# A change to a kernel

A Trainium2 kernel in raw Bass. Each change is traced through the code before it is run; then its result is given, and at the end why.

## The inputs

The reference program's inputs, by name, type and shape:

~~~text
x: float32 [32, 112, 256]
ctx_1024: float32 [32, 375, 256]
L0_attn_norm_w: float32 [256]
L0_attn_norm_b: float32 [256]
L0_attn_qkv_w: float32 [768, 256]
L0_attn_qkv_b: float32 [768]
L0_attn_proj_w: float32 [256, 256]
L0_attn_proj_b: float32 [256]
L0_xattn_w_cq: float32 [256]
L0_xattn_b_cq: float32 []
L0_xattn_w_c: float32 [256]
L0_xattn_b_c: float32 []
L0_xattn_w_q: float32 [256]
L0_xattn_b_q: float32 []
L0_xattn_W_l: float32 [256, 1024]
L0_xattn_b_l: float32 [256]
L0_ffn_gate_w: float32 [8, 256]
L0_ffn_correction_bias: float32 [8]
L0_ffn_Wg: float32 [8, 256, 128]
L0_ffn_Wu: float32 [8, 256, 128]
L0_ffn_Wd: float32 [8, 128, 256]
L0_ffn_Wg_s: float32 [256, 128]
L0_ffn_Wu_s: float32 [256, 128]
L0_ffn_Wd_s: float32 [128, 256]
~~~

## The kernel

This version passes the check below. Parts that the changes do not touch are left out, as marked.

~~~python
from contextlib import ExitStack
import numpy as np
import concourse.bass as bass
from concourse import mybir
F32 = mybir.dt.float32
F32R = mybir.dt.float32r
ALU = mybir.AluOpType
ACT = mybir.ActivationFunctionType
AX = mybir.AxisListType.X
P = 128
STREAMS = 4
LN_EPS = 1e-5
# ... lines 13 to 17 left out
def is_first(g):
    return isinstance(g, int) and g == 0
def f32(ap):
    return ap.bitcast(F32)
def decoder_layer(nc, x, ctx, ctx_t, norm_w, norm_b, qkv_wt, qk_b, v_b, proj_wt, proj_b, w_cq, b_cq, w_c, b_c,
                  w_q, b_q, wl_t, b_l, gate_t, corr, wg, wu, wd, wg_s, wu_s, wd_s, ident_in, tri8_in,
                  tri4_in, diag_in, out):
    B, L, D = x.shape
    S = ctx.shape[1]
    KB = D // P
    I = wg.shape[2]
    G = STREAMS
# ... lines 30 to 33 left out
    TOK = G * L
# ... lines 35 to 43 left out
        pe.matmul(dst, a_lo, b_hi, start=first, stop=False, **kw)
        pe.matmul(dst, a_hi, b_lo, start=False, stop=False, **kw)
        return pe.matmul(dst, a_hi, b_hi, start=False, stop=last, **kw)
    outer = ExitStack()
    with outer:
        bank = [outer.enter_context(nc.psum_tensor(f"bank{n}", [P, 512], F32)) for n in range(8)]
        ident = outer.enter_context(nc.sbuf_tensor("ident", [P, P], F32))
        held = outer.enter_context(nc.sbuf_tensor("held", [P, 1 + STREAMS], F32))
        x2_st = outer.enter_context(nc.semaphore("x2_stored"))
        def osb(name, shape, dt=F32):
            return outer.enter_context(nc.sbuf_tensor(name, shape, dt))
        def osem(name):
            return outer.enter_context(nc.semaphore(name))
# ... lines 57 to 129 left out
        def copy_logits(act, g):
            act.wait_ge(lg_mm, g + 1)
            act.activation(lgt[:, :], h_bank[0][0:2 * NEXP, :], ACT.Copy).then_inc(lgt_ok, 1)
        with ExitStack() as c1:
            def sb(name, shape, dt=F32):
                return c1.enter_context(nc.sbuf_tensor(name, shape, dt))
            def sem(name):
                return c1.enter_context(nc.semaphore(name))
# ... lines 138 to 143 stand in the diff
            wqkv_f = ctxf[:, 2:4, :, :].rearrange("p g b d -> p (g b d)").rearrange("p (k n) -> p k n", k=KB)
            wl_f = tmp_all[:, :, :].rearrange("p g (k n) -> p (g k) n", n=D)
            wqkv_hi, wqkv_lo = sb("wqkv_hi", [P, KB, 3 * D], F32R), sb("wqkv_lo", [P, KB, 3 * D], F32R)
            wp_hi, wp_lo = sb("wp_hi", [P, KB, D], F32R), sb("wp_lo", [P, KB, D], F32R)
            wl_hi, wl_lo = sb("wl_hi", [P, 4 * KB, D], F32R), sb("wl_lo", [P, 4 * KB, D], F32R)
# ... lines 149 to 154 stand in the diff
            b3, b_sum = sb("b3", [L, 3]), sb("b_sum", [L, 1])
            diag = sb("diag", [L, G, G])
            mhalf, eps, one, mone, pheld = (sb(n, [L, G]) for n in ("mhalf", "eps", "one", "mone", "pheld"))
            xt = sb("xt", [L, G, D])
            st1, mv1 = sb("st1", [L, G, 6]), sb("mv1", [L, G, 2])
            ln1 = sb("ln1", [L, 10, G])
            hh, res = h3[0:L, :, :], x2n[0:L, :, :]
            h_hi, h_lo = h3_hi0[:, :, 0:TOK], h3_lo0[:, :, 0:TOK]
            v_hi, v_lo = (v[:, :].rearrange("p (k t) -> p k t", k=KB) for v in (shared_hi, shared_lo))
            op_hi = [sb(f"op_hi{j}", [P, 512], F32R) for j in range(G)]
            op_lo = [sb(f"op_lo{j}", [P, 512], F32R) for j in range(G)]
            tmp = [tmp_all[:, j, :] for j in range(G)]
            smx, ssum, sinv = sb("smx", [P, G, 2]), sb("ssum", [P, G, 2]), sb("sinv", [P, G, 2])
# ... lines 168 to 170 left out
            cwc, rdot = sb("cwc", [L, D]), sb("rdot", [L, G])
# ... lines 172 to 179 left out
            smx2, ssum2, sinv2 = sb("smx2", [L, G]), sb("ssum2", [L, G]), sb("sinv2", [L, G])
            m4 = sb("m4", [L, G])
# ... lines 182 to 188 left out
            x4 = ctw
            x4_hi, x4_lo = cw_hi, cw_lo
            w_in, wpl_in, late_in, x_in = sem("qkv_weights_in"), sem("proj_and_l_weights_in"), sem("constants_in"), sem("x_in")
# ... lines 192 to 195 left out
            bias_mm, bias_ok = sem("bias_product"), sem("bias_ready")
            consts = sem("constants_set")
# ... lines 198 to 204 stand in the diff
            g_mm, g_hi_ok, g_lo_ok = sem("probs_proj_product"), sem("probs_proj_hi"), sem("probs_proj_lo")
            ao_mm, x1_ok, st2_ok, mv2_ok = sem("attention_out"), sem("x1_ready"), sem("ln2_stats"), sem("ln2_moments")
            r2a_ok, r2_ok, c_ok, x1b_ok = sem("ln2_var_eps"), sem("ln2_rstd"), sem("c_ready"), sem("x1_biased")
            rdot_ok = sem("row_term_ready")
# ... lines 209 to 211 left out
            s_mm, smx2_ok, exp2_ok, sinv2_ok = sem("similarity"), sem("sim_max"), sem("sim_exp"), sem("sim_inv_sum")
            m4_ok = sem("row_max_ready")
            t_a, a_hi_ok, a_lo_ok = sem("a_transposed"), sem("a_hi_ready"), sem("a_lo_ready")
            c2q_mm, c2q_ok, x3_ok = sem("c2q_product"), sem("c2q_copied"), sem("c_c2q_ready")
            t_x, x_hi_ok, x_lo_ok = sem("x23_transposed"), sem("x23_hi_ready"), sem("x23_lo_ready")
            t_m, mneg_ok, mexp_ok, minv_ok, mrow_ok = sem("m_transposed"), sem("m_max"), sem("m_exp"), sem("m_inv_sum"), sem("b_att_rows")
            t_b, b4_ok, bm_ok, q2c_mm, q2cr_ok = sem("b_att_transposed"), sem("b_att_columns"), sem("b_att_masked"), sem("q2c_product"), sem("q2c_rows")
            t_q, q2c_ok, x4_ok, x4_hi_ok, x4_lo_ok = sem("q2c_transposed"), sem("q2c_ready"), sem("x4_ready"), sem("x4_hi_ready"), sem("x4_lo_ready")
# ... lines 220 to 226 left out
            LN1_STEPS = 10
            block = c1.enter_context(nc.Block())
            @block.sync
            def _(sp):
# ... lines 231 to 283 left out
                for half, w in enumerate((wg_s, wu_s)):
                    sp.dma_start(gate_up_weights(shared_f)[:, half, :, :], w.rearrange("(k p) n -> p k n", p=P)).then_inc(shared_in, 16)
                sp.dma_start(shared_f[:, GU:GU + D], wd_s).then_inc(shared_in, 16)
                sp.wait_ge(x1_ok, G * NGRP)
                sp.wait_ge(x2_st, 16 * (NGRP - 1))
                load_norm(sp, 0)
# ... lines 290 to 302 stand in the diff
                for half in range(KB):
                    for k in range(KB):
                        last = pe.matmul(v_bank[1][:, half:half + 1], wqkv_f[:, k, 2 * D + half * P:2 * D + (half + 1) * P],
# ... lines 306 to 309 left out
                def z_q2c(g, q):
                    if q == 0:
                        pe.wait_ge(x4_lo_ok, g + 1)
                    for j in (2 * q, 2 * q + 1):
                        for k in range(KB):
                            last = mm3(pe, z_of(j), x4_hi[:, j, k, :], x4_lo[:, j, k, :], wl_hi[:, 3 * KB + k, :],
                                       wl_lo[:, 3 * KB + k, :], False, k == KB - 1, skip_group_check=True)
                    last.then_inc(z_mm, 1)
                def group(i, last_group):
# ... lines 319 to 328 stand in the diff
                        for half in range(KB):
                            q = slice(half * P, (half + 1) * P)
                            last = mm3(pe, bank[j][:, half * D:(half + 1) * D], op_hi[j][0:L, q], op_lo[j][0:L, q],
                                       op_hi[j][0:L, D:2 * D], op_lo[j][0:L, D:2 * D], True, True)
                        last.then_inc(sc_mm, 1)
                    def v_product(half):
                        pe.wait_ge(h_lo_ok, ev[G - 1])
                        n = slice(2 * D + half * P, 2 * D + (half + 1) * P)
# ... lines 337 to 350 left out
                    def attention_out(j):
                        if j == 0:
                            pe.wait_ge(v_lo_ok, KB * (i + 1))
                        pe.wait_ge(g_lo_ok, ev[j])
                        t = slice(j * L, (j + 1) * L)
                        for k in range(KB):
                            n = slice(k * D, (k + 1) * D)
                            last = mm3(pe, bank[j][0:L, 0:D], v_hi[:, k, t], v_lo[:, k, t], op_hi[j][:, n], op_lo[j][:, n],
                                       k == 0, k == KB - 1)
                        last.then_inc(ao_mm, 1)
# ... lines 361 to 372 left out
                    def similarity(j):
# ... lines 374 to 379 left out
                        last.then_inc(s_mm, 1)
                    qk_product(0)
                    qk_product(1)
                    qk_product(2)
                    qk_product(3)
                    scores(0)
# ... lines 386 to 404 stand in the diff
                    turn_c(3)
# ... lines 406 to 418 left out
                    pe.wait_ge(m4_ok, G * (i + 1))
                    pe.transpose(m_bank[0:G, 0:L], m4[:, :], ident[0:L, 0:L]).then_inc(t_m, 1)
                    for j in range(G):
                        pe.wait_ge(a_lo_ok, ev[j])
                        for b in range(NSB):
                            t = slice(b * L, (b + 1) * L)
# ... lines 425 to 430 stand in the diff
                        pe.wait_ge(x3_ok, ev[j])
                        for k in range(2 * KB):
                            last = pe.transpose(bank[j][:, k * L:(k + 1) * L], tmp[j][0:L, k * P:(k + 1) * P], ident[0:L, 0:L])
                        last.then_inc(t_x, 1)
                        if j == 0:
                            pe.transpose(m_bank[0:L, P:P + G], mrow[:, :], ident[0:G, 0:G]).then_inc(t_b, 1)
# ... lines 437 to 445 left out
                    def z_c2q(j):
# ... lines 447 to 449 left out
                        for k in range(2 * KB):
                            t = slice(k * L, (k + 1) * L)
                            mm3(pe, z_of(j), op_hi[j][:, t], op_lo[j][:, t], wl_hi[:, KB + k, :], wl_lo[:, KB + k, :], False, False,
                                skip_group_check=True)
                            if j == 0 and k == 0:
                                for h in range(KB):
                                    last = pe.transpose(m_bank[:, h * G:(h + 1) * G], q2c_row[:, h * P:(h + 1) * P], ident[0:G, 0:G])
# ... lines 457 to 466 stand in the diff
                        z_q2c(i, 0)
                        z_q2c(i, 1)
                    if last_group:
# ... lines 470 to 475 stand in the diff
                    group(i, False)
                group(NGRP - 1, True)
            @block.scalar
            def _(act):
                def residual(g):
                    act.wait_ge(x_in, 16 * (g + 1))
                    act.wait_ge(ln1_step, LN1_STEPS * (g + 1))
                    if not is_first(g):
                        act.wait_ge(x1_ok, G * g)
                    for j in range(G):
                        act.activation(res[:, j, :], xt[:, j, :], ACT.Identity, bias=ln1[:, 9, j:j + 1],
                                       scale=ln1[:, 7, j:j + 1]).then_inc(res0_ok, 1)
                def context_hi(i, j):
                    act.wait_ge(cx_in[j], 32 * (i + 1))
                    act.activation(ctxt_hi[:, j, :, 0:S], ctxtf[:, j, :, :], ACT.Copy)
                    act.activation(ctx_hi[:, j, :, :], ctxf[0:SB, j, :, :], ACT.Copy).then_inc(cx_hi_ok, 1)
# ... lines 492 to 519 stand in the diff
                        act.activation(v_hi[:, half, :], v_bank[half][:, 0:TOK], ACT.Identity,
                                       bias=v_bias[:, half:half + 1]).then_inc(v_hi_ok, 1)
                    def probs_proj_high(j):
                        act.wait_ge(g_mm, ev[j])
                        act.activation(op_hi[j][:, :], bank[j][:, :], ACT.Copy).then_inc(g_hi_ok, 1)
                    def c_high(j):
                        act.wait_ge(t_c, ev[j])
                        tc = bank[j][:, 0:KB * L].rearrange("p (k t) -> p k t", k=KB)
                        act.activation(ct[:, j, :, :], tc, ACT.Copy).then_inc(ct_ok, 1)
                        act.activation(c_hi[:, j, :, :], tc, ACT.Copy).then_inc(c_hi_ok, 1)
# ... lines 530 to 561 stand in the diff
                    for j in range(G):
                        act.wait_ge(smx2_ok, ev[j])
                        act.activation(tmp[j][0:L, 0:S], bank[j][0:L, 0:S], ACT.Exp, bias=smx2[:, j:j + 1],
                                       accum_out=ssum2[:, j:j + 1]).then_inc(exp2_ok, 1)
                    for j in range(G):
                        act.wait_ge(t_a, ev[j])
                        act.activation(op_hi[j][0:SB, 0:NSB * L], bank[j][0:SB, 0:NSB * L], ACT.Copy).then_inc(a_hi_ok, 1)
                    act.wait_ge(mneg_ok, i + 1)
                    act.activation(mexp[:, :], m_bank[0:G, 0:L], ACT.Exp, bias=mneg[:, :], accum_out=msum[:, :]).then_inc(mexp_ok, 1)
                    for j in range(G):
# ... lines 572 to 582 stand in the diff
                    if last:
                        x4_high(i)
# ... lines 585 to 605 stand in the diff
                group(NGRP - 1, True)
            @block.gpsimd
            def _(pool):
                def ln1_scalars(g):
                    pool.wait_ge(mv1_ok, G * (g + 1))
                    if not is_first(g):
# ... lines 612 to 631 left out
                def residual_bias(g):
                    for j in range(G):
                        pool.wait_ge(res0_ok, G * g + j + 1)
                        pool.tensor_tensor(res[:, j, :], res[:, j, :], pb_wide[:, :], ALU.add).then_inc(res_ok, 1)
                def context_lo(i, j):
# ... lines 637 to 649 stand in the diff
                        pool.tensor_tensor(r2a[:, j:j + 1], mv2[:, j, 1:2], eps[:, j:j + 1], ALU.add).then_inc(r2a_ok, 1)
                        pool.wait_ge(r2a_ok, ev[j])
                        pool.tensor_tensor(r2[:, j:j + 1], r2a[:, j:j + 1], mhalf[:, j:j + 1], ALU.pow).then_inc(r2_ok, 1)
                    def c_weighted(j):
                        pool.wait_ge(ct_ok, ev[j])
                        pool.tensor_tensor(pheld[:, j:j + 1], one[:, 0:1], one[:, 0:1], ALU.add)
# ... lines 656 to 666 left out
                    for j in range(G):
                        pool.wait_ge(c_ok, ev[j])
                        if j == 0:
                            pool.wait_ge(x2_st, 16 * (i + 1))
# ... lines 671 to 697 stand in the diff
                        dve.bn_aggr(mv1[:, j, :], st1[:, j, :]).then_inc(mv1_ok, 1)
                def normalise_h(g):
                    dve.wait_ge(ln1_step, LN1_STEPS * (g + 1))
                    if not is_first(g):
                        dve.wait_ge(t_h, G * g)
# ... lines 703 to 722 stand in the diff
                        dve.wait_ge(sc_mm, ev[j])
                        dve.reduce_max(smx[:, j, :], bank[j][:, :].rearrange("p (h k) -> p h k", h=KB), AX, negate=True).then_inc(smx_ok, 1)
                    def inv_sum(j):
                        dve.wait_ge(exp_ok, ev[j])
                        dve.reciprocal(sinv[:, j, :], ssum[:, j, :]).then_inc(sinv_ok, 1)
                    def probs_low(j):
# ... lines 729 to 735 stand in the diff
                        dve.wait_ge(ao_mm, ev[j])
                        dve.tensor_tensor(x1[:, j, :], bank[j][0:L, 0:D], res[:, j, :], ALU.add).then_inc(x1_ok, 1)
                    def x1_stats(j):
                        dve.wait_ge(x1_ok, ev[j])
                        dve.bn_stats(st2[:, j, :], x1[:, j, :]).then_inc(st2_ok, 1)
                    def x1_moments(j):
                        dve.wait_ge(st2_ok, ev[j])
                        dve.tensor_copy(held[0:L, 1 + j:2 + j], mhalf[:, 0:1])
                        dve.bn_aggr(mv2[:, j, :], st2[:, j, :]).then_inc(mv2_ok, 1)
                    def c_rows(j):
                        dve.wait_ge(r2_ok, ev[j])
                        dve.wait_ge(mv2_ok, ev[j])
                        dve.tensor_scalar(c[:, j, :], x1[:, j, :], mv2[:, j, 0:1], r2[:, j:j + 1], ALU.subtract, ALU.mult).then_inc(c_ok, 1)
                    def v_low(half):
                        dve.wait_ge(v_hi_ok, KB * i + half + 1)
                        dve.scalar_tensor_tensor(v_lo[:, half, :], v_bank[half][:, 0:TOK], v_bias[:, half:half + 1],
                                                 f32(v_hi[:, half, :]), ALU.add, ALU.subtract).then_inc(v_lo_ok, 1)
                    def probs_proj_low(j):
                        dve.wait_ge(g_hi_ok, ev[j])
                        dve.tensor_tensor(op_lo[j][:, :], bank[j][:, :], f32(op_hi[j][:, :]), ALU.subtract).then_inc(g_lo_ok, 1)
                    def c_low(j):
                        dve.wait_ge(c_hi_ok, ev[j])
                        dve.tensor_tensor(c_lo[:, j, :, :], bank[j][:, 0:KB * L].rearrange("p (k t) -> p k t", k=KB),
                                          f32(c_hi[:, j, :, :]), ALU.subtract).then_inc(c_lo_ok, 1)
# ... lines 760 to 836 stand in the diff
                            dve.reduce_max(mneg[:, :], m_bank[0:G, 0:L], AX, negate=True).then_inc(mneg_ok, 1)
# ... lines 838 to 843 stand in the diff
                    dve.tensor_scalar(mrow[:, :], mexp[:, :], minv[:, 0:1], None, ALU.mult).then_inc(mrow_ok, 1)
                    for j in range(G):
                        dve.wait_ge(c2q_ok, ev[j])
# ... lines 847 to 860 stand in the diff
                                          ALU.subtract).then_inc(x_lo_ok, 1)
# ... lines 862 to 880 stand in the diff
                        x2_sum(i, 0)
                        x2_sum(i, 1)
# ... lines 883 to 890 left out
                dve.memset(held[:, 0:1], 0.0).then_inc(x2_ok, PAIRS)
# ... lines 892 to 898 stand in the diff
                dve.tensor_scalar(nwq[:, :], nw[:, :], ATT_SCALE, None, ALU.mult).then_inc(nwq_ok, 1)
                dve.wait_ge(nwq_ok, 1)
                normalise_h(0)
                dve.wait_ge(w_split, QKV_SPLITS // 2)
                for k in range(KB):
                    for n, scale in qkv_parts:
                        dve.scalar_tensor_tensor(wqkv_lo[:, k, n], wqkv_f[:, k, n], scale[:, k:k + 1], f32(wqkv_hi[:, k, n]),
                                                 ALU.mult, ALU.subtract).then_inc(w_split, 1)
                dve.wait_ge(bias_mm, 1)
                dve.tensor_tensor(qk_bias[:, :], m_bank[0:L, :], qk_bias0[:, :], ALU.add).then_inc(qk_bias_ok, 1)
# ... lines 909 to 916 stand in the diff
                dve.wait_ge(late_in, 16 * LATE_LOADS)
                dve.reduce_sum(b_sum[:, :], b3[:, :], AX).then_inc(b_sum_ok, 1)
# ... lines 919 to 922 left out
                dve.tensor_tensor(gate[:, :, NEXP:2 * NEXP], gate_f[:, :, :], f32(gate[:, :, 0:NEXP]), ALU.subtract).then_inc(gate_ok, 1)
# ... lines 924 to 927 left out
        with ExitStack() as c2:
            def sb(name, shape, dt=F32):
                return c2.enter_context(nc.sbuf_tensor(name, shape, dt))
            def sem(name):
                return c2.enter_context(nc.semaphore(name))
# ... lines 933 to 1239 left out
def kernel(**inputs):
# ... lines 1241 to 1243 left out
    D = a["x"].shape[2]
# ... lines 1245 to 1266 left out
~~~

## The check

Each version is built for the chip and then run in the instruction-level simulator with its race detector on. The run must end, and the outputs must be finite and agree with the reference within bounds. A version can fail by a data race, a semaphore race, a deadlock, NaN or inf, wrong values, a read of memory that it has not written, or a refusal by the build. The simulator fills memory that was never written with NaN and refuses most reads of bytes that still belong to an earlier tile.

## Change 1, to the kernel above

~~~diff
--- before.py
+++ after.py
@@ -138,6 +138,7 @@
             v_bank = bank[6:8]
             z_bank = bank[4:6]
             m_bank = bank[6]
+            t_bank = bank[7]
             ctxf = sb("ctxf", [P, G, NSB, D])
             tmp_all = sb("tmp", [P, G, 512])
             assert 2 * NSB == 3 * KB
@@ -149,6 +150,8 @@
             nw, nb, nwq = sb("nw", [P, KB]), sb("nb", [P, KB]), sb("nwq", [P, KB])
             nb_wide = sb("nb_wide", [P, KB, L])
             qk_bias, qk_bias0 = sb("qk_bias", [L, 2 * D]), sb("qk_bias0", [L, 2 * D])
+            qk_rows, qk_row_hi = sb("qk_rows", [P, 2 * D], F32R), sb("qk_row_hi", [2, 2 * D], F32R)
+            two_ones = sb("two_ones", [P, L], F32R)
             v_bias, v_bias0 = sb("v_bias", [P, KB]), sb("v_bias0", [P, KB])
             pb_wide, bl_wide, wc_wide = sb("pb_wide", [L, D]), sb("bl_wide", [L, D]), sb("wc_wide", [L, D])
             wcq, wq = sb("wcq", [P, KB]), sb("wq", [P, KB])
@@ -198,7 +201,8 @@
             st1_ok, mv1_ok, ln1_step = sem("ln1_stats"), sem("ln1_moments"), sem("ln1_scalars")
             hh_ok, res0_ok, res_ok = sem("hh_ready"), sem("residual_scaled"), sem("residual_ready")
             t_h, h_hi_ok, h_lo_ok = sem("h_transposed"), sem("h_hi_ready"), sem("h_lo_ready")
-            qk_mm, qk_f_ok, qk_hi_ok, qk_lo_ok = sem("qk_product"), sem("qk_biased"), sem("qk_hi_ready"), sem("qk_lo_ready")
+            rows_set, rows_ok = sem("bias_rows_set"), sem("bias_rows_ready")
+            qk_mm, qk_hi_ok, qk_lo_ok = sem("qk_product"), sem("qk_hi_ready"), sem("qk_lo_ready")
             v_mm, v_hi_ok, v_lo_ok = sem("v_product"), sem("v_hi_ready"), sem("v_lo_ready")
             sc_mm, smx_ok, exp_ok, sinv_ok = sem("scores_product"), sem("scores_max"), sem("scores_exp"), sem("scores_inv_sum")
             w_hi_ok, w_lo_ok = sem("probs_hi_ready"), sem("probs_lo_ready")
@@ -290,13 +294,20 @@
                 group(NGRP - 1, True)
             @block.tensor
             def _(pe):
-                def turn_h(g):
-                    for j in range(G):
-                        pe.wait_ge(hh_ok, G * g + j + 1)
+                def turn_h(j):
+                    pe.wait_ge(hh_ok, j + 1)
+                    for k in range(KB):
+                        t = pe.transpose(bank[j][:, k * L:(k + 1) * L], hh[:, j, k * P:(k + 1) * P], ident[0:L, 0:L])
+                    t.then_inc(t_h, 1)
+                def turn_h_pair(g, q):
+                    pe.wait_ge(hh_ok, G * g + 2 * q + 2)
+                    for j in (2 * q, 2 * q + 1):
                         for k in range(KB):
-                            t = pe.transpose(bank[j][:, k * L:(k + 1) * L], hh[:, j, k * P:(k + 1) * P], ident[0:L, 0:L])
-                        t.then_inc(t_h, 1)
-                turn_h(0)
+                            n = (2 * k + j - 2 * q) * L
+                            t = pe.transpose(t_bank[:, n:n + L], hh[:, j, k * P:(k + 1) * P], ident[0:L, 0:L])
+                    t.then_inc(t_h, 2)
+                for j in range(G):
+                    turn_h(j)
                 pe.wait_ge(wide, 1)
                 for k in range(KB):
                     pe.matmul(m_bank[0:L, :], nb_wide[:, k, :], wqkv_f[:, k, 0:2 * D], start=(k == 0), stop=(k == KB - 1))
@@ -319,10 +330,11 @@
                     ev = [G * i + j + 1 for j in range(G)]
                     def qk_product(j):
                         pe.wait_ge(h_lo_ok, ev[j])
+                        pe.matmul(bank[j][0:L, :], two_ones[:, :], qk_rows[:, :], start=True, stop=False)
                         for k in range(KB):
                             t = slice(j * L, (j + 1) * L)
                             last = mm3(pe, bank[j][0:L, :], h_hi[:, k, t], h_lo[:, k, t], wqkv_hi[:, k, 0:2 * D],
-                                       wqkv_lo[:, k, 0:2 * D], k == 0, k == KB - 1)
+                                       wqkv_lo[:, k, 0:2 * D], False, k == KB - 1)
                         last.then_inc(qk_mm, 1)
                     def scores(j):
                         pe.wait_ge(qk_lo_ok, ev[j])
@@ -386,19 +398,19 @@
                     scores(1)
                     scores(2)
                     scores(3)
+                    if not is_first(i):
+                        z_q2c(i - 1, 0)
+                        z_q2c(i - 1, 1)
                     v_product(0)
                     probs_proj(0)
                     v_product(1)
                     probs_proj(1)
                     probs_proj(2)
+                    attention_out(0)
                     probs_proj(3)
-                    attention_out(0)
                     attention_out(1)
                     attention_out(2)
                     attention_out(3)
-                    if not is_first(i):
-                        z_q2c(i - 1, 0)
-                        z_q2c(i - 1, 1)
                     turn_c(0)
                     turn_c(1)
                     turn_c(2)
@@ -425,6 +437,8 @@
                             last = mm3(pe, bank[j][0:L, 0:D], op_hi[j][0:SB, t], op_lo[j][0:SB, t], ctx_hi[:, j, b, :],
                                        ctx_lo[:, j, b, :], b == 0, b == NSB - 1)
                         last.then_inc(c2q_mm, 1)
+                    if not last_group:
+                        turn_h_pair(i + 1, 0)
                     for j in range(2):
                         if j == 0:
                             pe.wait_ge(mrow_ok, i + 1)
@@ -457,10 +471,10 @@
                                 last.then_inc(t_q, 1)
                     z_c2q(0)
                     z_c2q(1)
+                    if not last_group:
+                        pe.wait_ge(h_lo_ok, G * (i + 1) + 2)
+                        turn_h_pair(i + 1, 1)
                     z_c2q(2)
-                    if not last_group:
-                        pe.wait_ge(x_lo_ok, ev[G - 1])
-                        turn_h(i + 1)
                     z_c2q(3)
                     if last_group:
                         turn_h3(pe, 0)
@@ -470,6 +484,7 @@
                         pe.wait_ge(gate_ok, 1)
                         logits(pe, 0, h3_hi0, h3_lo0)
                 pe.wait_ge(bias_ok, 2)
+                pe.wait_ge(rows_ok, 1)
                 pe.wait_ge(w_split, QKV_SPLITS)
                 group(0, False)
                 with pe.Fori(1, NGRP - 1) as i:
@@ -492,28 +507,31 @@
                 def x4_high(g):
                     act.wait_ge(x4_ok, g + 1)
                     act.activation(x4_hi[:, :, :, :], x4[:, :, :, :], ACT.Copy).then_inc(x4_hi_ok, 1)
-                def h_high(g):
-                    for j in range(G):
-                        act.wait_ge(t_h, G * g + j + 1)
-                        act.activation(h_hi[:, :, j * L:(j + 1) * L], bank[j][:, 0:KB * L].rearrange("p (k t) -> p k t", k=KB),
-                                       ACT.Copy).then_inc(h_hi_ok, 1)
+                def h_high(j):
+                    act.wait_ge(t_h, j + 1)
+                    act.activation(h_hi[:, :, j * L:(j + 1) * L], bank[j][:, 0:KB * L].rearrange("p (k t) -> p k t", k=KB),
+                                   ACT.Copy).then_inc(h_hi_ok, 1)
+                def h_high_pair(g, q):
+                    act.wait_ge(t_h, G * g + 2 * q + 2)
+                    act.activation(h_hi[:, :, 2 * q * L:(2 * q + 2) * L], t_bank[:, 0:2 * KB * L].rearrange("p (k t) -> p k t", k=KB),
+                                   ACT.Copy).then_inc(h_hi_ok, 2)
                 def group(i, last):
                     ev = [G * i + j + 1 for j in range(G)]
                     def qk_high(j):
-                        act.wait_ge(qk_f_ok, ev[j])
-                        act.activation(op_hi[j][0:L, :], tmp[j][0:L, :], ACT.Copy).then_inc(qk_hi_ok, 1)
+                        act.wait_ge(qk_mm, ev[j])
+                        act.activation(op_hi[j][0:L, :], bank[j][0:L, :], ACT.Copy).then_inc(qk_hi_ok, 1)
                     def exps(j):
                         act.wait_ge(smx_ok, ev[j])
                         for half in range(KB):
                             n = slice(half * D, (half + 1) * D)
-                            e = act.activation(tmp[j][:, n], bank[j][:, n], ACT.Exp, bias=smx[:, j, half:half + 1],
+                            e = act.activation(bank[j][:, n], bank[j][:, n], ACT.Exp, bias=smx[:, j, half:half + 1],
                                                accum_out=ssum[:, j, half:half + 1])
                         e.then_inc(exp_ok, 1)
                     def probs_high(j):
                         act.wait_ge(sinv_ok, ev[j])
                         for half in range(KB):
                             n = slice(half * D, (half + 1) * D)
-                            w = act.activation(op_hi[j][:, n], tmp[j][:, n], ACT.Copy, scale=sinv[:, j, half:half + 1])
+                            w = act.activation(op_hi[j][:, n], bank[j][:, n], ACT.Copy, scale=sinv[:, j, half:half + 1])
                         w.then_inc(w_hi_ok, 1)
                     def v_high(half):
                         act.wait_ge(v_mm, KB * i + half + 1)
@@ -530,32 +548,31 @@
                     def c_weighted_high(j):
                         act.wait_ge(ctw_ok, ev[j])
                         act.activation(cw_hi[:, j, :, :], ctw[:, j, :, :], ACT.Copy).then_inc(cw_hi_ok, 1)
+                    qk_high(0)
+                    qk_high(1)
                     if not is_first(i):
                         x4_high(i - 1)
-                    qk_high(0)
-                    qk_high(1)
-                    context_hi(i, 3)
                     qk_high(2)
                     qk_high(3)
                     exps(0)
+                    exps(1)
                     probs_high(0)
-                    exps(1)
                     exps(2)
                     probs_high(1)
                     exps(3)
+                    v_high(0)
                     probs_high(2)
                     probs_high(3)
-                    v_high(0)
+                    probs_proj_high(0)
                     v_high(1)
-                    probs_proj_high(0)
                     probs_proj_high(1)
                     probs_proj_high(2)
                     probs_proj_high(3)
                     c_high(0)
                     c_high(1)
                     c_high(2)
+                    c_weighted_high(0)
                     c_high(3)
-                    c_weighted_high(0)
                     c_weighted_high(1)
                     c_weighted_high(2)
                     c_weighted_high(3)
@@ -572,11 +589,13 @@
                         act.wait_ge(c2q_mm, ev[j])
                         act.wait_ge(sinv2_ok, ev[j])
                         act.activation(tmp[j][0:L, 0:D], bank[j][0:L, 0:D], ACT.Copy, scale=sinv2[:, j:j + 1]).then_inc(c2q_ok, 1)
+                    if not last:
+                        h_high_pair(i + 1, 0)
                     for j in range(G):
                         act.wait_ge(t_x, ev[j])
                         act.activation(op_hi[j][:, 0:2 * KB * L], bank[j][:, 0:2 * KB * L], ACT.Copy).then_inc(x_hi_ok, 1)
-                        if j % 2 and not last:
-                            context_hi(i + 1, j // 2)
+                        if j == 1 and not last:
+                            context_hi(i + 1, 0)
                         if j == 1 and last:
                             act.wait_ge(shared_in, 48)
                             act.activation(shared_hi[:, 0:GU + D], shared_f[:, :], ACT.Copy).then_inc(shared_hi_ok, 1)
@@ -585,21 +604,25 @@
                         h3_high(act, 0, h3_hi0)
                         copy_logits(act, 0)
                     else:
-                        h_high(i + 1)
+                        h_high_pair(i + 1, 1)
+                        residual(i + 1)
+                        context_hi(i + 1, 1)
                         context_hi(i + 1, 2)
-                        residual(i + 1)
+                        context_hi(i + 1, 3)
                 act.wait_ge(nwq_ok, 1)
                 for k in range(KB):
                     for n, scale in qkv_parts:
                         act.activation(wqkv_hi[:, k, n], wqkv_f[:, k, n], ACT.Copy, scale=scale[:, k:k + 1]).then_inc(w_split, 1)
+                for j in range(G):
+                    h_high(j)
                 context_hi(0, 0)
-                h_high(0)
                 context_hi(0, 1)
                 residual(0)
                 act.wait_ge(wpl_in, 32)
                 act.activation(wp_hi[:, :, :], wp_f[:, :, :], ACT.Copy)
                 act.activation(wl_hi[:, :, :], wl_f[:, :, :], ACT.Copy).then_inc(w2_hi_ok, 1)
                 context_hi(0, 2)
+                context_hi(0, 3)
                 group(0, False)
                 with act.Fori(1, NGRP - 1) as i:
                     group(i, False)
@@ -637,13 +660,16 @@
                     pool.wait_ge(cx_hi_ok, G * i + j + 1)
                     pool.tensor_tensor(ctxt_lo[:, j, :, 0:S], ctxtf[:, j, :, :], f32(ctxt_hi[:, j, :, 0:S]), ALU.subtract)
                     pool.tensor_tensor(ctx_lo[:, j, :, :], ctxf[0:SB, j, :, :], f32(ctx_hi[:, j, :, :]), ALU.subtract).then_inc(cx_lo_ok, 1)
+                def x4_low(g):
+                    pool.wait_ge(x4_hi_ok, g + 1)
+                    pool.tensor_tensor(x4_lo[:, :, :, :], x4[:, :, :, :], f32(x4_hi[:, :, :, :]), ALU.subtract).then_inc(x4_lo_ok, 1)
                 def group(i, last):
                     ev = [G * i + j + 1 for j in range(G)]
-                    for j in range(G):
-                        pool.wait_ge(qk_hi_ok, ev[j])
-                        pool.tensor_tensor(op_lo[j][0:L, :], tmp[j][0:L, :], f32(op_hi[j][0:L, :]), ALU.subtract).then_inc(qk_lo_ok, 1)
+                    context_lo(i, 1)
+                    if not is_first(i):
+                        x4_low(i - 1)
+                    residual_bias(i)
                     context_lo(i, 2)
-                    residual_bias(i)
                     context_lo(i, 3)
                     def rstd2(j):
                         pool.wait_ge(mv2_ok, ev[j])
@@ -671,27 +697,28 @@
                         pool.tensor_tensor(x2b[:, j, :], x1[:, j, :], bl_wide[:, :], ALU.add).then_inc(x1b_ok, 1)
                     if not last:
                         ln1_scalars(i + 1)
+                        pool.wait_ge(x3_ok, ev[G - 1])
                         context_lo(i + 1, 0)
-                        context_lo(i + 1, 1)
                     else:
                         rstd3(pool, 0)
+                        x4_low(i)
                 pool.wait_ge(consts, 6)
                 ln1_scalars(0)
                 pool.wait_ge(late_in, 16 * LATE_LOADS)
                 context_lo(0, 0)
-                context_lo(0, 1)
                 group(0, False)
                 with pool.Fori(1, NGRP - 1) as i:
                     group(i, False)
                 group(NGRP - 1, True)
             @block.vector
             def _(dve):
+                def ln1_stats(g, j):
+                    if j == 0:
+                        dve.wait_ge(x_in, 16 * (g + 1))
+                        if not is_first(g):
+                            dve.wait_ge(ln1_step, LN1_STEPS * g)
+                    dve.bn_stats(st1[:, j, :], xt[:, j, :]).then_inc(st1_ok, 1)
                 def ln1_moments(g):
-                    dve.wait_ge(x_in, 16 * (g + 1))
-                    if not is_first(g):
-                        dve.wait_ge(ln1_step, LN1_STEPS * g)
-                    for j in range(G):
-                        dve.bn_stats(st1[:, j, :], xt[:, j, :]).then_inc(st1_ok, 1)
                     dve.wait_ge(st1_ok, G * (g + 1))
                     dve.tensor_copy(held[0:L, 0:1], mhalf[:, 0:1])
                     for j in range(G):
@@ -703,20 +730,21 @@
                     for j in range(G):
                         dve.tensor_scalar(hh[:, j, :], xt[:, j, :], mv1[:, j, 0:1], ln1[:, 6, j:j + 1], ALU.subtract,
                                           ALU.mult).then_inc(hh_ok, 1)
-                def x4_low(g):
-                    dve.wait_ge(x4_hi_ok, g + 1)
-                    dve.tensor_tensor(x4_lo[:, :, :, :], x4[:, :, :, :], f32(x4_hi[:, :, :, :]), ALU.subtract).then_inc(x4_lo_ok, 1)
                 def x2_sum(g, q):
                     dve.wait_ge(x1b_ok, G * (g + 1))
                     dve.wait_ge(z_mm, PAIRS * g + q + 1)
                     dve.tensor_tensor(x2b[:, 2 * q:2 * q + 2, :], z_bank[q][0:L, :].rearrange("p (g d) -> p g d", g=2),
                                       x2b[:, 2 * q:2 * q + 2, :], ALU.add).then_inc(x2_ok, 1)
-                def h_low(g):
-                    for j in range(G):
-                        dve.wait_ge(h_hi_ok, G * g + j + 1)
-                        t = slice(j * L, (j + 1) * L)
-                        dve.tensor_tensor(h_lo[:, :, t], bank[j][:, 0:KB * L].rearrange("p (k t) -> p k t", k=KB),
-                                          f32(h_hi[:, :, t]), ALU.subtract).then_inc(h_lo_ok, 1)
+                def h_low(j):
+                    dve.wait_ge(h_hi_ok, j + 1)
+                    t = slice(j * L, (j + 1) * L)
+                    dve.tensor_tensor(h_lo[:, :, t], bank[j][:, 0:KB * L].rearrange("p (k t) -> p k t", k=KB),
+                                      f32(h_hi[:, :, t]), ALU.subtract).then_inc(h_lo_ok, 1)
+                def h_low_pair(g, q):
+                    dve.wait_ge(h_hi_ok, G * g + 2 * q + 2)
+                    t = slice(2 * q * L, (2 * q + 2) * L)
+                    dve.tensor_tensor(h_lo[:, :, t], t_bank[:, 0:2 * KB * L].rearrange("p (k t) -> p k t", k=KB),
+                                      f32(h_hi[:, :, t]), ALU.subtract).then_inc(h_lo_ok, 2)
                 def group(i, last):
                     ev = [G * i + j + 1 for j in range(G)]
                     def score_max(j):
@@ -729,7 +757,7 @@
                         dve.wait_ge(w_hi_ok, ev[j])
                         for half in range(KB):
                             n = slice(half * D, (half + 1) * D)
-                            w = dve.scalar_tensor_tensor(op_lo[j][:, n], tmp[j][:, n], sinv[:, j, half:half + 1], f32(op_hi[j][:, n]),
+                            w = dve.scalar_tensor_tensor(op_lo[j][:, n], bank[j][:, n], sinv[:, j, half:half + 1], f32(op_hi[j][:, n]),
                                                          ALU.mult, ALU.subtract)
                         w.then_inc(w_lo_ok, 1)
                     def x1_sum(j):
@@ -760,77 +788,90 @@
                     def c_weighted_low(j):
                         dve.wait_ge(cw_hi_ok, ev[j])
                         dve.tensor_tensor(cw_lo[:, j, :, :], ctw[:, j, :, :], f32(cw_hi[:, j, :, :]), ALU.subtract).then_inc(cw_lo_ok, 1)
-                    def qk_biased(j):
-                        dve.wait_ge(qk_mm, ev[j])
-                        dve.tensor_tensor(tmp[j][0:L, :], bank[j][0:L, :], qk_bias[:, :], ALU.add).then_inc(qk_f_ok, 1)
-                    qk_biased(0)
-                    qk_biased(1)
-                    qk_biased(2)
-                    qk_biased(3)
-                    score_max(0)
-                    if not is_first(i):
-                        x4_low(i - 1)
-                    inv_sum(0)
-                    score_max(1)
-                    score_max(2)
-                    probs_low(0)
-                    inv_sum(1)
-                    score_max(3)
-                    inv_sum(2)
-                    probs_low(1)
-                    inv_sum(3)
-                    probs_low(2)
-                    v_low(0)
-                    probs_low(3)
-                    v_low(1)
-                    probs_proj_low(0)
-                    probs_proj_low(1)
-                    probs_proj_low(2)
-                    probs_proj_low(3)
-                    dve.wait_ge(res_ok, G * (i + 1))
-                    x1_sum(0)
-                    x1_sum(1)
-                    x1_stats(0)
-                    x1_stats(1)
-                    x1_moments(0)
-                    x1_sum(2)
-                    x1_moments(1)
-                    x1_sum(3)
-                    x1_stats(2)
-                    c_rows(0)
-                    x1_moments(2)
-                    x1_stats(3)
-                    c_rows(1)
-                    x1_moments(3)
-                    c_low(0)
-                    c_rows(2)
-                    c_rows(3)
-                    if not is_first(i):
-                        x2_sum(i - 1, 0)
-                    c_low(1)
-                    c_low(2)
-                    c_low(3)
-                    c_weighted_low(0)
-                    c_weighted_low(1)
-                    c_weighted_low(2)
-                    if not is_first(i):
-                        x2_sum(i - 1, 1)
-                    c_weighted_low(3)
-                    for j in range(G):
-                        dve.wait_ge(s_mm, ev[j])
-                        dve.reduce_max(smx2[:, j:j + 1], bank[j][0:L, 0:S], AX, negate=True).then_inc(smx2_ok, 1)
+                    def qk_low(j):
+                        dve.wait_ge(qk_hi_ok, ev[j])
+                        dve.tensor_tensor(op_lo[j][0:L, :], bank[j][0:L, :], f32(op_hi[j][0:L, :]), ALU.subtract).then_inc(qk_lo_ok, 1)
+                    def row_term(j):
                         dve.wait_ge(c_ok, ev[j])
                         if j:
                             dve.wait_ge(rdot_ok, ev[j - 1])
                         dve.scalar_tensor_tensor(cwc[:, :], c[:, j, :], 1.0, wc_wide[:, :], ALU.mult, ALU.mult,
                                                  accum_out=rdot[:, j:j + 1]).then_inc(rdot_ok, 1)
-                    for j in range(G):
-                        dve.wait_ge(smx2_ok, ev[j])
-                        dve.wait_ge(rdot_ok, ev[j])
-                        dve.scalar_tensor_tensor(m4[:, j:j + 1], rdot[:, j:j + 1], b_sum[:, 0:1], smx2[:, j:j + 1], ALU.add,
-                                                 ALU.subtract).then_inc(m4_ok, 1)
-                        dve.wait_ge(exp2_ok, ev[j])
-                        dve.reciprocal(sinv2[:, j:j + 1], ssum2[:, j:j + 1]).then_inc(sinv2_ok, 1)
+                    def sim_max(j):
+                        dve.wait_ge(s_mm, ev[j])
+                        dve.reduce_max(smx2[:, j:j + 1], bank[j][0:L, 0:S], AX, negate=True).then_inc(smx2_ok, 1)
+                    qk_low(0)
+                    qk_low(1)
+                    qk_low(2)
+                    qk_low(3)
+                    score_max(0)
+                    score_max(1)
+                    inv_sum(0)
+                    score_max(2)
+                    inv_sum(1)
+                    probs_low(0)
+                    score_max(3)
+                    inv_sum(2)
+                    if not is_first(i):
+                        x2_sum(i - 1, 0)
+                    probs_low(1)
+                    inv_sum(3)
+                    if not is_first(i):
+                        x2_sum(i - 1, 1)
+                    v_low(0)
+                    probs_low(2)
+                    probs_low(3)
+                    probs_proj_low(0)
+                    v_low(1)
+                    probs_proj_low(1)
+                    probs_proj_low(2)
+                    dve.wait_ge(res_ok, G * (i + 1))
+                    x1_sum(0)
+                    x1_stats(0)
+                    probs_proj_low(3)
+                    x1_moments(0)
+                    x1_sum(1)
+                    x1_stats(1)
+                    x1_sum(2)
+                    x1_moments(1)
+                    c_rows(0)
+                    x1_stats(2)
+                    x1_sum(3)
+                    x1_moments(2)
+                    c_rows(1)
+                    x1_stats(3)
+                    c_low(0)
+                    x1_moments(3)
+                    c_rows(2)
+                    c_rows(3)
+                    c_low(1)
+                    c_weighted_low(0)
+                    c_low(2)
+                    c_weighted_low(1)
+                    c_low(3)
+                    c_weighted_low(2)
+                    c_weighted_low(3)
+                    row_term(0)
+                    row_term(1)
+                    sim_max(0)
+                    if not last:
+                        ln1_stats(i + 1, 0)
+                    sim_max(1)
+                    if not last:
+                        ln1_stats(i + 1, 1)
+                    sim_max(2)
+                    if not last:
+                        ln1_stats(i + 1, 2)
+                    sim_max(3)
+                    if not last:
+                        ln1_stats(i + 1, 3)
+                        ln1_moments(i + 1)
+                    row_term(2)
+                    row_term(3)
+                    dve.wait_ge(smx2_ok, ev[G - 1])
+                    dve.wait_ge(rdot_ok, ev[G - 1])
+                    dve.scalar_tensor_tensor(m4[:, :], rdot[:, :], b_sum[:, 0:1], smx2[:, :], ALU.add,
+                                             ALU.subtract).then_inc(m4_ok, G)
                     for j in range(G):
                         if j == 1:
                             dve.wait_ge(t_m, i + 1)
@@ -838,6 +879,11 @@
                         dve.wait_ge(a_hi_ok, ev[j])
                         dve.tensor_tensor(op_lo[j][0:SB, 0:NSB * L], bank[j][0:SB, 0:NSB * L], f32(op_hi[j][0:SB, 0:NSB * L]),
                                           ALU.subtract).then_inc(a_lo_ok, 1)
+                        if j == 1:
+                            dve.wait_ge(exp2_ok, ev[G - 1])
+                            dve.reciprocal(sinv2[:, :], ssum2[:, :]).then_inc(sinv2_ok, G)
+                    if not last:
+                        normalise_h(i + 1)
                     dve.wait_ge(mexp_ok, i + 1)
                     dve.reciprocal(minv[:, :], msum[:, :]).then_inc(minv_ok, 1)
                     dve.wait_ge(minv_ok, i + 1)
@@ -847,14 +893,14 @@
                         dve.tensor_tensor(tmp[j][0:L, D:2 * D], tmp[j][0:L, 0:D], c[:, j, :], ALU.mult).then_inc(x3_ok, 1)
                         if j == 0 and last:
                             moments3(dve, 0)
-                        elif j == 0:
-                            ln1_moments(i + 1)
                         if j == 1:
                             dve.wait_ge(t_b, i + 1)
                             dve.tensor_copy(b4[:, :], m_bank[0:L, P:P + G]).then_inc(b4_ok, 1)
                             dve.wait_ge(b4_ok, i + 1)
                             dve.tensor_tensor(bm[:, :, :], diag[:, :, :], b4[:, :].unsqueeze(2).to_broadcast([L, G, G]),
                                               ALU.mult).then_inc(bm_ok, 1)
+                    if not last:
+                        h_low_pair(i + 1, 0)
                     for j in range(G):
                         dve.wait_ge(x_hi_ok, ev[j])
                         dve.tensor_tensor(op_lo[j][:, 0:2 * KB * L], bank[j][:, 0:2 * KB * L], f32(op_hi[j][:, 0:2 * KB * L]),
@@ -862,19 +908,16 @@
                         if j == 1:
                             dve.wait_ge(q2c_mm, i + 1)
                             dve.tensor_copy(q2c_row[:, :], m_bank[0:G, D:2 * D]).then_inc(q2cr_ok, 1)
-                    if not last:
-                        normalise_h(i + 1)
                     dve.wait_ge(t_q, i + 1)
                     dve.tensor_copy(q2c[:, :, :], m_bank[:, 0:KB * G].rearrange("p (k g) -> p k g", k=KB)).then_inc(q2c_ok, 1)
                     if not last:
-                        h_low(i + 1)
+                        h_low_pair(i + 1, 1)
                     dve.wait_ge(q2c_ok, i + 1)
                     for k in range(KB):
                         w = dve.tensor_tensor(x4[:, :, k, :], ct[:, :, k, :], q2c[:, k, :].unsqueeze(2).to_broadcast([P, G, L]), ALU.mult)
                     w.then_inc(x4_ok, 1)
                     if last:
                         normalise3(dve, 0)
-                        x4_low(i)
                         h3_low(dve, 0, h3_hi0, h3_lo0)
                         dve.wait_ge(shared_hi_ok, 1)
                         dve.tensor_tensor(shared_lo[:, 0:GU + D], shared_f[:, :], f32(shared_hi[:, 0:GU + D]), ALU.subtract).then_inc(shared_lo_ok, 1)
@@ -892,7 +935,13 @@
                 dve.wait_ge(x2_ok, PAIRS)
                 dve.memset(f32(ctxt_hi[:, :, :, S:SP_]), 0.0).then_inc(consts, 1)
                 dve.memset(f32(ctxt_lo[:, :, :, S:SP_]), 0.0).then_inc(consts, 1)
+                dve.memset(f32(qk_rows[:, :]), 0.0).then_inc(rows_set, 1)
+                dve.memset(f32(two_ones[:, :]), 0.0).then_inc(rows_set, 1)
+                dve.wait_ge(rows_set, 2)
+                dve.memset(f32(two_ones[0:2, :]), 1.0).then_inc(rows_set, 1)
                 dve.wait_ge(consts, 6)
+                for j in range(G):
+                    ln1_stats(0, j)
                 ln1_moments(0)
                 dve.wait_ge(w_in, 16 * QKV_LOADS)
                 dve.tensor_copy(nb_wide[:, :, :], nb[:, :].unsqueeze(2).to_broadcast([P, KB, L])).then_inc(wide, 1)
@@ -909,8 +958,14 @@
                 dve.tensor_tensor(v_bias[:, :], v_bank[1][:, 0:KB], v_bias0[:, :], ALU.add).then_inc(bias_ok, 1)
                 dve.wait_ge(qk_bias_ok, 1)
                 dve.tensor_scalar(qk_bias[:, 0:D], qk_bias[:, 0:D], ATT_SCALE, None, ALU.mult).then_inc(bias_ok, 1)
-                h_low(0)
                 dve.wait_ge(bias_ok, 2)
+                dve.tensor_copy(qk_row_hi[:, :], qk_bias[0:2, :]).then_inc(rows_set, 1)
+                dve.wait_ge(rows_set, 4)
+                dve.tensor_tensor(qk_rows[0:2, :], qk_bias[0:2, :], f32(qk_row_hi[:, :]), ALU.subtract).then_inc(rows_set, 1)
+                dve.wait_ge(rows_set, 5)
+                dve.tensor_copy(qk_rows[0:1, :], f32(qk_row_hi[0:1, :])).then_inc(rows_ok, 1)
+                for j in range(G):
+                    h_low(j)
                 dve.wait_ge(w2_hi_ok, 1)
                 dve.tensor_tensor(wp_lo[:, :, :], wp_f[:, :, :], f32(wp_hi[:, :, :]), ALU.subtract).then_inc(w2_split, 1)
                 dve.tensor_tensor(wl_lo[:, :, :], wl_f[:, :, :], f32(wl_hi[:, :, :]), ALU.subtract).then_inc(w2_split, 1)
~~~

### Trace

1. Hunks in order.
- `t_bank = bank[7]`, the same bank as `v_bank[1]`.
- New SBUF: `qk_rows`, `qk_row_hi`, `two_ones`. Semaphores: `rows_set`, `rows_ok` added, `qk_f_ok` removed.
- PE: `turn_h(j)` for group 0, `turn_h_pair` afterwards. The bias enters `qk_product` as a matmul with `start=True`. `z_q2c(i-1)` moves before `v_product(0)`, and `attention_out(0)` before `probs_proj(3)`. Pair 0 is turned after c2q, pair 1 after `z_c2q(1)`; the `x_lo_ok` wait goes.
- ACT: `h_high_pair`; `qk_high` reads PSUM; `exps` runs in place in `bank[j]`; context splits move.
- Pool: loses qk_lo, gains `x4_low`, and waits on `x3_ok`.
- DVE: `qk_low` from PSUM, new order, merged m4 and sinv2, earlier LN1 work, bias-row setup.

2. Bias rows. Does PE read only set bytes? `qk_rows` and `two_ones` are zeroed over 128 partitions (rows_set 2), and DVE waits 2 before writing ones to `two_ones[0:2]` (3). After `bias_ok` 2, `qk_row_hi` is copied (4). After wait 4, the remainder goes to rows 0 and 1 (5). After wait 5, row 0 becomes hi, giving `rows_ok`. PE waits `rows_ok` 1 before group 0, which covers all of it. Row 0 is hi and row 1 is lo, so two ones give hi+lo in every output row. Rows 0 and 1 of `qk_bias` need to agree: the matmul part comes from `nb_wide`, broadcast over L. The load of `qk_bias0` is left out, but the old add applied one bias row per token, so equal rows are implied. ATT_SCALE is applied to the Q half before `bias_ok` reaches 2.

3. Operands. 0 and 1 are exact in F32R, and the other F32R writes come from DVE with F32R output. The bias matmul covers `bank[j][0:L, 0:512]`, one bank, with `start=True`; the following mm3 passes `False`, so its products add. Growth is 2048 + 2048 + 4L bytes, about 4.5 KiB; the total cannot be formed.

4. QK from PSUM. ACT waits `qk_mm`, DVE waits `qk_hi_ok`, PE `scores(j)` waits `qk_lo_ok` before rewriting bank j. ACT and DVE take turns on the bank. Losing `tmp` here also removes the first writes over `wl_f`; the next writer is the similarity Exp, behind DVE's wl_lo through `smx2_ok`.

5. In-place exps. `score_max` has finished (`smx_ok`) before ACT writes bank j. `probs_high` follows `sinv_ok`, which follows `exp_ok` on the second half; ACT's queue is strict FIFO per the Trainium skill's PSUM page. `probs_low` reads the bank after `w_hi_ok`. Can `probs_proj(j)` overwrite too soon? Its wait is in left-out lines; it consumes `op_lo[j]`, which `probs_low` produces by reading that bank, so a wait that makes the operand valid also protects the bank.

6. Pair layout. n = (2k + j - 2q)L: for two streams and k=0,1 this gives columns 0, L, 2L, 3L. The view `(k t)` over 2·KB·L columns has t = 2L, matching `h_hi[:, :, 2qL:(2q+2)L]`. With L at most 128 that is at most 512 columns.

7. Counts. After the prologue `t_h` = `h_hi_ok` = `h_lo_ok` = 4. For g=1: pair 0 raises each to 6 and its waits are 4+0+2 = 6; pair 1 raises to 8, wait 8. A middle g: 4g+2, 4g+4. `qk_product(0)` at 4g+1 is met by the pair's increment. `normalise_h(g)` waits `t_h` 4g, so old `hh` was read.

8. Bank 7 reuse. Pair 0 of i+1 writes it after `attention_out(0)` of group i waited `v_lo_ok` KB(i+1), so v_high(1) and v_low(1) are done. Pair 1 waits `h_lo_ok` 4(i+1)+2, after both pair 0 readers. `v_product` in the next group waits `ev[G-1]`, so pair 1 has been read. `h_hi` and `h_lo` are overwritten only after PE passed group i's qk and v products.

9. The removed `x_lo_ok, ev[G - 1]` wait protected banks 0–3. Who protects `qk_product` of i+1 now? Pair 0's `h_lo` comes before the x_lo loop on DVE, so `h_lo_ok` 4(i+1)+1 is not enough. PE however passes `z_c2q(0..3)` first, reading each `op_lo[j]` made by the x_lo step from bank j. Lines 447 to 449 with its wait are left out; correct data there needs x_lo of each j, and that step waits `x_hi_ok`. Closed by that dependence.

10. x4. ACT `x4_high(i-1)` waits `x4_ok` i; Pool waits `x4_hi_ok` i; PE `z_q2c` waits `x4_lo_ok` i. `c_weighted` later overwrites `ctw` only after `ct_ok`, behind PE's turn_c, behind that same wait. `cw_hi`/`cw_lo` are rewritten behind `ctw_ok`. v_product(0) into bank 6 is now behind x4 and thus behind `q2c_ok`.

11. Front-half deadlock trace. PE reaches `attention_out(0)` before `probs_proj(3)`, needing v_lo(1) and g_lo(0). DVE reaches those after probs_low(3), which needs only ACT's `probs_high(3)`; ACT's v_high(0) needs v_product(0), and v_high(1) needs v_product(1), both earlier on PE. DVE then runs probs_proj_low(1), (2), from products before `attention_out(0)`; `x1_sum(0)` needs ao(0) and Pool's early residual; only afterwards comes probs_proj_low(3). No cycle.

12. C half. `c_low(0)` precedes `x1_moments(3)`; it needs turn_c(0), c_rows(0), r2(0), none needing moments(3). `c_weighted_low(0)` needs ACT past c_high(2), thus c_rows(2), already issued. Pool's call order there is left out, but rstd2 for all j is available by then.

13. LN1 of i+1. `ln1_stats` waits x_in; the SP lines are left out, but the natural preconditions, hh and res0 of group i, finished in the previous group or the prologue. `ln1_moments` feeds Pool's `ln1_scalars` before Pool's `x3_ok` wait, so `normalise_h(i+1)` can proceed, PE gets `hh_ok`, then t_b, and DVE's j==1 wait is met. `h_low_pair(0)` follows ACT's `h_high_pair(0)`, itself after c2q. Pair 1 needs x_lo(1), earlier on DVE. No cycle.

14. Merged statistics. m4 waits smx2 and rdot at `ev[3]`, increments 4; PE waits 4(i+1). sinv2 waits exp2 `ev[3]`, increments 4; ACT's `ev[j]` is met. DVE's reciprocal at j==1 needs exp2, ahead of a_hi on ACT.

15. Context. ACT order is 0 to 3, and Pool's waits match. `context_hi(i+1,0)` follows t_x of 1, behind every c2q. Group 0's `context_hi(0,3)` now precedes group 0; its load replaces `wqkv_f`, whose readers are all prologue work. That SP gate is left out. The last group adds `x4_low(i)` after `rstd3`, whose moments DVE issued earlier.

16. No fault follows from the printed lines. The riskiest new access is `qk_product` of i+1 into banks 0–3 without the old wait; PE's own `z_c2q` over `op_lo[j]` closes it. The residue is the unseen SP gates and the unseen SBUF total. The forecast is a pass.

Verdict before the run: it passes the check (chance of passing: 81 in 100).

### Result

The version passed the check.

## Why change 1 passed

A near version failed with a data race:

~~~text
PsumBankConflict: PSUM bank conflict (core 0): Activation READ(bank7) and the earlier PE WRITE(bank7) both use PSUM bank 7, partitions 0-31, and nothing orders them: the earlier instruction is PE instruction #259 and engine Activation is only synchronized with PE instructions through #257.
Prior Instruction I-516 :  PE Matmult out=[dt.float32@bank7_set+336:[[512, 128], [1, 112]]] in=[dt.float32@ident_set:[[128, 112], [1, 112]], dt.float32@h3_set+384:[[1024, 112], [1, 128]]] start_tensor_calc=True stop_tensor_calc=True is_transpose=True tile_size=(128, 128) tile_position=(0, 0)  update:S[h_transposed]++1
[cut]
~~~

From that version to this one (the hunks that bear on the fault; 6 others are left out):

~~~diff
--- before.py
+++ after.py
@@ -295,11 +295,18 @@
             @block.tensor
             def _(pe):
-                def turn_h(g, j, dst):
-                    pe.wait_ge(hh_ok, G * g + j + 1)
+                def turn_h(j):
+                    pe.wait_ge(hh_ok, j + 1)
                     for k in range(KB):
-                        t = pe.transpose(dst[:, k * L:(k + 1) * L], hh[:, j, k * P:(k + 1) * P], ident[0:L, 0:L])
+                        t = pe.transpose(bank[j][:, k * L:(k + 1) * L], hh[:, j, k * P:(k + 1) * P], ident[0:L, 0:L])
                     t.then_inc(t_h, 1)
+                def turn_h_pair(g, q):
+                    pe.wait_ge(hh_ok, G * g + 2 * q + 2)
+                    for j in (2 * q, 2 * q + 1):
+                        for k in range(KB):
+                            n = (2 * k + j - 2 * q) * L
+                            t = pe.transpose(t_bank[:, n:n + L], hh[:, j, k * P:(k + 1) * P], ident[0:L, 0:L])
+                    t.then_inc(t_h, 2)
                 for j in range(G):
-                    turn_h(0, j, bank[j])
+                    turn_h(j)
                 pe.wait_ge(wide, 1)
                 for k in range(KB):
@@ -432,6 +439,5 @@
                         last.then_inc(c2q_mm, 1)
                     if not last_group:
-                        for j in range(2):
-                            turn_h(i + 1, j, t_bank[:, j * KB * L:(j + 1) * KB * L])
+                        turn_h_pair(i + 1, 0)
                     for j in range(2):
                         if j == 0:
@@ -468,6 +474,5 @@
                     if not last_group:
                         pe.wait_ge(h_lo_ok, G * (i + 1) + 2)
-                        for j in range(2, G):
-                            turn_h(i + 1, j, t_bank[:, (j - 2) * KB * L:(j - 1) * KB * L])
+                        turn_h_pair(i + 1, 1)
                     z_c2q(2)
                     z_c2q(3)
@@ -503,8 +508,12 @@
                     act.wait_ge(x4_ok, g + 1)
                     act.activation(x4_hi[:, :, :, :], x4[:, :, :, :], ACT.Copy).then_inc(x4_hi_ok, 1)
-                def h_high(g, j, src):
-                    act.wait_ge(t_h, G * g + j + 1)
-                    act.activation(h_hi[:, :, j * L:(j + 1) * L], src.rearrange("p (k t) -> p k t", k=KB),
+                def h_high(j):
+                    act.wait_ge(t_h, j + 1)
+                    act.activation(h_hi[:, :, j * L:(j + 1) * L], bank[j][:, 0:KB * L].rearrange("p (k t) -> p k t", k=KB),
                                    ACT.Copy).then_inc(h_hi_ok, 1)
+                def h_high_pair(g, q):
+                    act.wait_ge(t_h, G * g + 2 * q + 2)
+                    act.activation(h_hi[:, :, 2 * q * L:(2 * q + 2) * L], t_bank[:, 0:2 * KB * L].rearrange("p (k t) -> p k t", k=KB),
+                                   ACT.Copy).then_inc(h_hi_ok, 2)
                 def group(i, last):
                     ev = [G * i + j + 1 for j in range(G)]
@@ -582,6 +591,5 @@
                         act.activation(tmp[j][0:L, 0:D], bank[j][0:L, 0:D], ACT.Copy, scale=sinv2[:, j:j + 1]).then_inc(c2q_ok, 1)
                     if not last:
-                        for j in range(2):
-                            h_high(i + 1, j, t_bank[:, j * KB * L:(j + 1) * KB * L])
+                        h_high_pair(i + 1, 0)
                     for j in range(G):
                         act.wait_ge(t_x, ev[j])
~~~

The weakest place is the reuse of bank 7 for two transposed streams. The near version signalled each stream alone with `t.then_inc(t_h, 1)`, and ACT's `h_high` waited `t_h` at `G * g + j + 1`. ACT could therefore read stream 0 from `t_bank` while PE still wrote stream 1 into the same bank.

The message fits. With L = 112, KB = 2 and D = 256, output offset 336 is 3·112 and input offset 384 is 256 + 128, which is j = 1, k = 1. Activation is synchronized through PE #257, and the write is #259. The Activation instruction is not named; it is likely the j = 0 `h_high` read. That read covers columns 0 to 223, disjoint from the write, but the rule (the message and the Trainium skill's PSUM page) goes by bank and 32-partition quadrant, not by address.

Here one `t.then_inc(t_h, 2)` follows all four transposes, and `act.wait_ge(t_h, G * g + 2 * q + 2)` needs both streams: 6 and 8 for g = 1. `pe.wait_ge(h_lo_ok, G * (i + 1) + 2)` holds pair 1 until pair 0 has been read. Group 0 is safe with single increments because each stream has its own `bank[j]`. On the chip: not run.

The trace in hindsight. The forecast was right. Step 7 decided it: pair 0 raises `t_h` to 6 and its wait is 6, so ACT starts after both streams; step 8 orders pair 1 behind pair 0's readers. The conflict inside a pair, one stream read while the other is written in the same bank, was never posed as a question, and step 16 named banks 0–3 as the riskiest access instead.

Steps 5, 9, 12, 13 and 15 rested partly on left-out lines: the waits of `probs_proj` and `z_c2q`, Pool's order, and the SP gates. Step 3 left the space total open. The pass settles these for the simulator and the build only.

To carry over. When two streams' PSUM results are packed into one bank and quadrant, check that the reader on another engine waits for the last write to that bank, not just for the columns it reads, or that the later write is held until the reader is done.
